# A change to a kernel

A Trainium2 kernel in raw Bass. Each change is traced through the code before it is run; then its result is given, and at the end why.

## The inputs

From the reference program:

~~~python
kernel_name = 'mk_dlrm_tower_d1_rec_r8_e086f3'
~~~

The reference program's inputs, by name, type and shape:

~~~text
dense_ctx: float32 [512, 16]
ids: int32 [512, 39]
tbl_0: float32 [125000, 16]
tbl_1: float32 [12500, 16]
tbl_2: float32 [12500, 16]
tbl_3: float32 [12500, 16]
tbl_4: float32 [1000, 16]
tbl_5: float32 [12500, 16]
tbl_6: float32 [1000, 16]
tbl_7: float32 [12500, 16]
tbl_8: float32 [125000, 16]
tbl_9: float32 [1250, 16]
tbl_10: float32 [1000, 16]
tbl_11: float32 [12500, 16]
tbl_12: float32 [1250, 16]
tbl_13: float32 [1250, 16]
tbl_14: float32 [1250, 16]
tbl_15: float32 [125000, 16]
tbl_16: float32 [1250, 16]
tbl_17: float32 [1250, 16]
tbl_18: float32 [1000, 16]
tbl_19: float32 [1250, 16]
tbl_20: float32 [1000, 16]
tbl_21: float32 [12500, 16]
tbl_22: float32 [12500, 16]
tbl_23: float32 [1250, 16]
tbl_24: float32 [1000, 16]
tbl_25: float32 [1250, 16]
tbl_26: float32 [12500, 16]
tbl_27: float32 [1000, 16]
tbl_28: float32 [1000, 16]
tbl_29: float32 [12500, 16]
tbl_30: float32 [12500, 16]
tbl_31: float32 [1250, 16]
tbl_32: float32 [12500, 16]
tbl_33: float32 [1000, 16]
tbl_34: float32 [12500, 16]
tbl_35: float32 [1000, 16]
tbl_36: float32 [12500, 16]
tbl_37: float32 [125000, 16]
tbl_38: float32 [1250, 16]
W_top1: float32 [400, 512]
b_top1: float32 [512]
W_top2: float32 [512, 256]
b_top2: float32 [256]
W_top3: float32 [256, 1]
L0_rec_f0: float32 [1521, 128]
L0_rec_f1: float32 [4992, 128]
L0_rec_f2: float32 [4992, 128]
~~~

## The kernel

This version passes the check below. Parts that the changes do not touch are left out, as marked.

~~~python
from contextlib import ExitStack
import numpy as np
import concourse.bass as bass
from concourse import mybir
BATCH, FIELDS, DIM, CROSS, CONTEXT = 512, 39, 16, 128, 16
HIDDEN1, HIDDEN2 = 512, 256
P = 128
GROUPS = P // FIELDS
GF = GROUPS * FIELDS
SPT = P // DIM
SPS = SPT * GROUPS
TILES = BATCH // SPT
STEPS = -(-TILES // GROUPS)
LAST_TILES = TILES - (STEPS - 1) * GROUPS
SHIFTS = (FIELDS + 1) // 2
PAIR_CHUNKS = -(-SHIFTS // GROUPS)
AGAIN = PAIR_CHUNKS * GROUPS - 1
FCOLS = FIELDS + 1
YF = 4
Y_CHUNKS = -(-FIELDS // YF)
Y_BANKS = 5
W1_PIECES = 6
W1_COLS = FIELDS * CROSS // W1_PIECES
FIRST_CHUNKS = 3
FIRST_GATHERS = -(-SPT // GROUPS)
FIRST_COLS = FIRST_GATHERS * GROUPS * DIM
FIRST_IDS = GROUPS * FIRST_GATHERS
WARM_UP = 23
SHIFTED = (FIELDS + PAIR_CHUNKS - 1) * GROUPS
S_BUFS = (PAIR_CHUNKS + 1) * GROUPS * P // BATCH
W2_FIELDS = 3
MLP_LOADS = 12
W2_WHOLE = 6
W2_EVERY = (FIELDS - W2_WHOLE) // W2_WHOLE
W2_LOADS = [W2_WHOLE // W2_FIELDS, 6, FIELDS // W2_FIELDS]
INIT_V, INIT_G, MULT_V, ADD_V, ADD_G = range(5)
KIND = [INIT_V, INIT_G, MULT_V, ADD_V, ADD_G, MULT_V, ADD_V, ADD_G, MULT_V, ADD_V]
SLOT = {c: i for i, c in enumerate(c for c in range(Y_CHUNKS) if KIND[c] in (ADD_V, ADD_G))}
def chunk_fields(c):
    return min(YF, FIELDS - c * YF)
PRODUCTS = sum(k != MULT_V for k in KIND)
PRODUCTS_TO = [sum(k != MULT_V for k in KIND[:c + 1]) for c in range(Y_CHUNKS)]
V_STEPS = [chunk_fields(c) if KIND[c] == MULT_V else 1 if KIND[c] == ADD_V else 0
           for c in range(Y_CHUNKS)]
V_OPS_TO = [sum(V_STEPS[:c + 1]) for c in range(Y_CHUNKS)]
V_OPS = V_OPS_TO[-1]
G_OPS_TO = [sum(k == ADD_G for k in KIND[:c + 1]) for c in range(Y_CHUNKS)]
G_OPS = G_OPS_TO[-1]
AT_ROWS = 2
AT_MULTIPLY = [2, 3, 5, 8, 11, 14, 17]
AT_SUM = [7, 10, 13, 16, 19, 22, 25]
AT_R0 = 29
AT_ROWS_FIRST = 16
AT_MULTIPLY_FIRST = [20, 21, 22, 23, 24, 25, 26]
AT_SUM_FIRST = [22, 23, 24, 25, 26, 27, 28]
AT_MULTIPLY_SECOND = [5, 6, 8, 10, 12, 14, 17]
AT_SUM_SECOND = [9, 11, 13, 15, 17, 20, 23]
FIRST_ADDS_AT = {5: 4, 8: 7}
TILE_ROWS_AT = {2: 1, 4: 2}
TILE_SPREAD_AT = {2: 1, 11: 2}
TILE_SPREAD_ON_AT = {3: 1, 12: 2}
TILE_PAIRS_AT = {3: 1, 13: 2}
TILE_PAIRS_ON_AT = {4: 1, 14: 2}
TILE_SUMS_AT = {6: 1, 15: 2}
TILE_SUMS_ON_AT = {7: 1, 17: 2}
def multiplies_at(s):
    if isinstance(s, int) and s < 2:
        return AT_MULTIPLY_SECOND if s else AT_MULTIPLY_FIRST
    return AT_MULTIPLY
def rows_at(s):
    return AT_ROWS_FIRST if isinstance(s, int) and s == 0 else AT_ROWS
def is_first(s):
    return isinstance(s, int) and s == 0
def sums_at(s):
    if isinstance(s, int) and s < 2:
        return AT_SUM_SECOND if s else AT_SUM_FIRST
    return AT_SUM
PAIR_BUFS = 3
GATHERS_BEGUN = 4
GATHERS_AT = [(4, 5), (6,), (7,), (0,), (1, 2), (3,)]
FIRST_GATHERS_AT = [
    [[(1, tuple(range(SPT)))], [], [(2, (0, 1, 2, 3))], [(2, (4, 5))], [(2, (6, 7))], []],
    [[(3, (0, 1))], [(3, (2, 3))], [(3, (4, 5))], [(3, (6, 7))], [(4, (0, 1))], [(4, (2, 3))]],
]
AT_FOLD, AT_X2 = 2, 3
AT_S = 8
R1_LATE = 2
def program(nc, ids, offsets, table, identity, spread, w0_upper, w0_lower, w1, w2, dense, wt1,
            wt1_context, bt1, wt2, bt2, wt3, out):
    f32, f32r, i32 = mybir.dt.float32, mybir.dt.float32r, mybir.dt.int32
    ALU, ACT, AX = mybir.AluOpType, mybir.ActivationFunctionType, mybir.AxisListType
    ctx = ExitStack()
    with ctx:
        def sb(name, shape, dtype):
            return ctx.enter_context(nc.sbuf_tensor(name, shape, dtype))
        def ps(name):
            return ctx.enter_context(nc.psum_tensor(name, [P, 512], f32))
        def sem(name):
            return ctx.enter_context(nc.semaphore(name))
        ids_sb = sb("ids_sb", [GF, FIRST_IDS + (STEPS - 1) * SPT], i32)
        rows_sb = sb("rows_sb", [GF, FIRST_IDS + (STEPS - 1) * SPT], i32)
        offsets_sb = sb("offsets_sb", [GF, 1], i32)
        identity_sb = sb("identity_sb", [GF, GF], f32)
        w0 = sb("w0", [GF, PAIR_CHUNKS * CROSS], f32)
        pairs = sb("pairs", [GF, PAIR_BUFS, GROUPS * P], f32)
        w1_hi = sb("w1_hi", [P, FIELDS * CROSS], f32r)
        with ExitStack() as until_layer_2:
            w1_lo = until_layer_2.enter_context(
                nc.sbuf_tensor("w1_lo", [P, FIELDS * CROSS], f32r))
        with ExitStack() as until_w2_rounded:
            w2_raw = until_w2_rounded.enter_context(
                nc.sbuf_tensor("w2_raw", [P, FIELDS * CROSS], f32))
        w2_lo = sb("w2_lo", [P, FIELDS * CROSS], f32r)
        w2_hi = w1_hi
        w2_whole = sb("w2_whole", [P, W2_WHOLE * CROSS], f32)
        wt1_sb = sb("wt1_sb", [P, 3, HIDDEN1], f32)
        wt1_context_raw = sb("wt1_context_raw", [3 * CONTEXT, HIDDEN1], f32)
        wt1_context_parts = sb("wt1_context_parts", [3 * CONTEXT, HIDDEN1], f32r)
        wt2_sb = sb("wt2_sb", [P, HIDDEN1 // P, HIDDEN2], f32)
        wt3_sb = sb("wt3_sb", [P, HIDDEN2 // P], f32)
        bt1_sb = sb("bt1_sb", [P, HIDDEN1 // P], f32)
        bt2_sb = sb("bt2_sb", [P, HIDDEN2 // P], f32)
        dense_raw = sb("dense_raw", [3 * CONTEXT, BATCH], f32)
        dense_parts = sb("dense_parts", [3 * CONTEXT, BATCH], f32r)
        rows_now = sb("rows_now", [GF, 2, SPT], i32)
        gathered = sb("gathered", [GF, 2, P], f32)
        x0_rows = sb("x0_rows", [P, 2, GROUPS, FCOLS], f32)
        x0_diag = sb("x0_diag", [P, 2, GROUPS, SPT * FCOLS], f32)
        x1_hi = sb("x1_hi", [P, 2, GROUPS * P], f32r)
# ... lines 130 to 136 left out
        with ExitStack() as until_rounded:
            S = until_rounded.enter_context(nc.sbuf_tensor("S", [P, FCOLS, BATCH], f32))
# ... lines 139 to 150 left out
        with ExitStack() as early:
            def sb_early(name, shape, dtype):
                return early.enter_context(nc.sbuf_tensor(name, shape, dtype))
# ... lines 154 to 157 left out
        h2 = acc_v
        free, cols = W2_WHOLE, HIDDEN1 // P * HIDDEN2 // BATCH
        wt2_hi, wt2_lo = [s_lo[:, free + i * cols:free + (i + 1) * cols, :].rearrange(
            "p f b -> p (f b)").rearrange("p (k m) -> p k m", m=HIDDEN2) for i in range(2)]
        wt1_hi, wt1_lo = [s_lo[:, free + 2 * cols + i, :] for i in range(2)]
        r2_hi, r2_lo = [s_lo[:, free + 2 * cols + 2 + i, :] for i in range(2)]
        h1_hi, h1_lo = [s_lo[:, free + 2 * cols + 4 + i * HIDDEN1 // P:
                             free + 2 * cols + 4 + (i + 1) * HIDDEN1 // P, :] for i in range(2)]
        LAYER_FIELDS = 2 * cols + 2
        y_sb = y_row[0:1, :]
# ... lines 168 to 172 left out
        scratch = [nc.dram_tensor(f"x0_scratch{i}", [FIELDS + AGAIN, GROUPS * P], f32).ap()
# ... lines 174 to 181 left out
        mlp_loaded = sem("mlp_loaded")
        w2_loaded = [sem(f"w2_loaded{i}") for i in range(len(W2_LOADS) - 1)]
        rows_known = sem("rows_known")
        rows_taken = sem("rows_taken")
# ... lines 186 to 216 left out
        s_hi_ready, s_lo_ready = sem("s_hi_ready"), sem("s_lo_ready")
        w2_hi_ready, w2_lo_ready = sem("w2_hi_ready"), sem("w2_lo_ready")
        s_used = sem("s_used")
        context_rounded, context_ready = sem("context_rounded"), sem("context_ready")
        r2_made = sem("r2_made")
        r2_hi_ready, r2_lo_ready = sem("r2_hi_ready"), sem("r2_lo_ready")
# ... lines 223 to 228 left out
        def loads_to(s):
            return s * 2 * 16 - 16
        def gathers_to(par, pair):
            return (pair + par) * SPT * 16
        def tile_parts(s):
            return s + GROUPS
        def writes_to(par, pair):
            return (pair + par) * 2 * 16
        def pair_rows(c):
            return GF
        def wait(engine, semaphore, value):
            if not isinstance(value, int) or value > 0:
                engine.wait_ge(semaphore, value)
        def y_bank(c):
            return y_ps[c % Y_BANKS]
        def rep_bank(t):
            return (y_ps[0] if t == 0 else s_ps)[0:GF, 0:P]
        def shifted_place(c):
            if c < FIRST_CHUNKS:
                return s_ps[0:GF, (c + 1) * P:(c + 2) * P]
            return rows_ps[0:GF, (c - FIRST_CHUNKS) * P:(c - FIRST_CHUNKS + 1) * P]
        def wait_chunk_used(engine, c, n):
            if KIND[c] == MULT_V:
                wait(engine, v_op, n * V_OPS + V_OPS_TO[c])
            else:
                wait(engine, prod_ready, n * PRODUCTS + PRODUCTS_TO[c])
        def tiles_of(s):
            return LAST_TILES if isinstance(s, int) and s == STEPS - 1 else GROUPS
        def has(s, ahead):
            return not isinstance(s, int) or s + ahead < STEPS
        def run_steps(engine, step, last_pairs=1):
            step(0, 0, 0)
            step(1, 1, 0)
            with engine.Fori(1, STEPS // 2 - last_pairs) as k:
                step(k * 2, 0, k)
                step(k * 2 + 1, 1, k)
            for s in range(STEPS - 2 * last_pairs, STEPS):
                step(s, s % 2, s // 2)
        block = ctx.enter_context(nc.Block())
        @block.sync
        def _(sp):
# ... lines 270 to 273 left out
            sp.dma_start(spread_sb, spread).then_inc(spread_loaded, 16)
            cols = W1_COLS
            for i in range(W1_PIECES):
                if i == 1:
                    sp.wait_ge(first_begun, 1)
                sp.dma_start(w1_raw[:, i * cols:(i + 1) * cols],
                             w1[:, i * cols:(i + 1) * cols]).then_inc(w1_loaded[i], 16)
            def load_later():
                for dst, src in ((wt1_sb[:, :, :], wt1), (wt2_sb[:, :, :], wt2),
                                 (wt3_sb[:, :], wt3), (bt1_sb[:, :], bt1), (bt2_sb[:, :], bt2),
                                 (w2_whole[:, :], w2[:, 0:W2_WHOLE * CROSS])):
                    sp.dma_start(dst, src).then_inc(mlp_loaded, 16)
                for i in range(3):
                    rows = slice(i * CONTEXT, (i + 1) * CONTEXT)
                    sp.dma_start(wt1_context_raw[rows, :], wt1_context).then_inc(mlp_loaded, 16)
                    sp.dma_start(dense_raw[rows, :], dense).then_inc(mlp_loaded, 16)
            def to_scratch_and_back(s, par, pair):
# ... lines 291 to 301 left out
                wait(sp, pairs_ready, (s - 1) * PAIR_CHUNKS)
                first = isinstance(s, int) and s == 1
                repeated = bass.AP(tensor=scratch[par].tensor, offset=0,
                                   ap=[[GROUPS * P, FIELDS], [0, GROUPS], [1, GROUPS * P]])
                sp.dma_start(x0_rep[:, :], repeated).then_inc(
                    x0_first_loaded if first else x0_loaded, 16)
                for begin, end in ((0, FIRST_CHUNKS), (FIRST_CHUNKS, PAIR_CHUNKS)) if first else (
                        (0, PAIR_CHUNKS),):
                    shifted = bass.AP(
                        tensor=scratch[par].tensor, offset=begin * GROUPS * P,
                        ap=[[GROUPS * P, FIELDS], [PAIR_CHUNKS * GROUPS * P, GROUPS],
                            [1, (end - begin) * GROUPS * P]])
                    sp.dma_start(x0_shifted[:, begin * GROUPS * P:end * GROUPS * P], shifted).then_inc(
                        x0_first_loaded if first and begin == 0 else x0_loaded, 16)
            def diag(s, par, pair):
                sp.wait_ge(rows_copied, tile_parts(s))
                sp.sem_inc(sp_waits_over, 1)
                wait(sp, s_made, (s - 1) * GROUPS)
                sp.sem_inc(sp_waits_over, 1)
                for b in range(SPT):
                    rows = slice(b * DIM, (b + 1) * DIM)
                    sp.dma_start(x0_diag[rows, par, :, b * FCOLS:(b + 1) * FCOLS],
                                 x0_rows[rows, par, :, :]).then_inc(diag_loaded[par], 16)
            sp.wait_ge(diag_cleared, 1)
            diag(0, 0, 0)
            to_scratch_and_back(1, 1, 0)
            diag(1, 1, 0)
            to_scratch_and_back(2, 0, 1)
            load_later()
            diag(2, 0, 1)
            to_scratch_and_back(3, 1, 1)
            with sp.Fori(2, STEPS // 2) as k:
                diag(k * 2 - 1, 1, k - 1)
                to_scratch_and_back(k * 2, 0, k)
                diag(k * 2, 0, k)
                to_scratch_and_back(k * 2 + 1, 1, k)
            diag(STEPS - 1, 1, STEPS // 2 - 1)
            sp.wait_ge(y_for_scalar, TILES * PRODUCTS)
            sp.wait_ge(y_for_vector, TILES * (Y_CHUNKS - PRODUCTS))
            for i in range(len(W2_LOADS) - 1):
                cols = slice(W2_LOADS[i] * W2_FIELDS * CROSS, W2_LOADS[i + 1] * W2_FIELDS * CROSS)
                sp.dma_start(w2_raw[:, cols], w2[:, cols]).then_inc(w2_loaded[i], 16)
            sp.wait_ge(y_ready, 1)
            sp.dma_start(out, y_sb[:, :]).then_inc(out_written, 16)
            sp.wait_ge(out_written, 16)
        @block.gpsimd
        def _(gp):
            def take_rows(s, par, pair):
                wait(gp, gather_done[par], gathers_to(par, pair - 1))
                gp.sem_inc(waits_over, 1)
                nc.gpsimd.tensor_copy(
                    rows_now[:, par, :],
                    rows_sb[:, bass.ds(s * SPT + FIRST_IDS - SPT, SPT)]).then_inc(rows_taken, 1)
            def gather(s, par, pair, which):
                gp.wait_ge(rows_taken, s)
                wait(gp, transposed, s - 2)
                wait(gp, scratch_written[par], writes_to(par, pair - 1))
                gp.sem_inc(waits_over, 1)
                for r in which:
                    nc.gpsimd.indirect_dma_start(
                        out=gathered[:, par, r * DIM:(r + 1) * DIM], out_offset=None, in_=table,
                        in_offset=bass.IndirectOffsetOnAxis(ap=rows_now[:, par, r:r + 1], axis=0),
                    ).then_inc(gather_done[par], 16)
            def add(s, par, t, c):
                n, tp = s * GROUPS + t, (par * GROUPS + t) % 2
                width = chunk_fields(c) * CROSS
                gp.wait_ge(prod_ready, n * PRODUCTS + PRODUCTS_TO[c])
                wait(gp, g_op, n * G_OPS + G_OPS_TO[c] - 1)
                nc.gpsimd.tensor_tensor(acc_g[:, tp, 0:width], acc_g[:, tp, 0:width],
                                        prod[:, SLOT[c], 0:width], ALU.add).then_inc(g_op, 1)
            def step(s, par, pair):
                for t in range(tiles_of(s)):
                    for i, c in enumerate(c for c in range(Y_CHUNKS) if KIND[c] == ADD_G):
                        if i < 2:
                            at = t * 2 + i
                            if isinstance(s, int) and s < 2:
                                for of, which in FIRST_GATHERS_AT[s][at]:
                                    if which[0] == 0:
                                        take_rows(of, of % 2, of // 2)
                                    gather(of, of % 2, of // 2, which)
                            elif GATHERS_AT[at][0] >= GATHERS_BEGUN:
                                if has(s, 2):
                                    gather(s + 2, par, pair + 1, GATHERS_AT[at])
                            elif has(s, 3):
                                if GATHERS_AT[at][0] == 0:
                                    take_rows(s + 3, 1 - par, pair + 1 + par)
                                gather(s + 3, 1 - par, pair + 1 + par, GATHERS_AT[at])
                        if not is_first(s) or t > 0:
                            add(s, par, t, c)
            gp.wait_ge(ids_loaded, 32)
            nc.gpsimd.tensor_tensor(rows_sb[:, :], ids_sb[:, :],
                                    offsets_sb[:, :].to_broadcast(
                                        [GF, FIRST_IDS + (STEPS - 1) * SPT]),
                                    ALU.add).then_inc(rows_known, 1)
            gp.wait_ge(rows_known, 1)
            for r in range(FIRST_IDS):
                nc.gpsimd.indirect_dma_start(
                    out=first_gathered[:, r * DIM:(r + 1) * DIM], out_offset=None, in_=table,
                    in_offset=bass.IndirectOffsetOnAxis(ap=rows_sb[:, r:r + 1], axis=0),
                ).then_inc(first_done[r // FIRST_GATHERS], 16)
                if r == FIRST_GATHERS - 1:
                    gp.sem_inc(first_begun, 1)
            run_steps(gp, step, 2)
            for i in range(W2_LOADS[0], FIELDS // W2_FIELDS):
                cols = slice(i * W2_FIELDS * CROSS, (i + 1) * W2_FIELDS * CROSS)
                gp.wait_ge(w2_hi_ready, i - W2_LOADS[0] + 1)
                nc.gpsimd.tensor_tensor(
                    w2_lo[:, cols], w2_raw[:, cols],
                    w2_hi[:, cols], ALU.subtract).then_inc(w2_lo_ready, 1)
        @block.scalar
        def _(act):
            def copy_rows(s, par, pair):
                tiles = tiles_of(s)
                act.wait_ge(transposed, s)
                wait(act, v_op, (s - 1) * GROUPS * V_OPS)
                wait(act, diag_loaded[par], pair * SPT * 16)
                nc.scalar.activation(
                    x0_rows[:, par, 0:tiles, 0:FIELDS],
                    rows_ps[:, 0:GF].rearrange("p (f t) -> p t f", t=GROUPS)[:, 0:tiles, :],
                    ACT.Copy).then_inc(rows_copied, 1)
            def round_x1(s, par):
                width = tiles_of(s) * P
                act.wait_ge(pairs_used, s * PAIR_CHUNKS)
                nc.scalar.activation(x1_hi[:, par, 0:width], x1_ps[:, 0:width],
                                     ACT.Copy).then_inc(x1_hi_ready, 1)
            def copy_rep(t):
                act.wait_ge(x0_spread, t * 3 + (1 if t == 0 else 2))
                wait(act, first_pairs, t * 2)
                nc.scalar.activation(first_rep, rep_bank(t), ACT.Copy).then_inc(rep_ready, 1)
            def copy_tile_rows(t):
                act.wait_ge(transposed_first, t + 1)
                nc.scalar.activation(x0_rows[:, 0, t, 0:FIELDS],
                                     x1_ps[:, GROUPS * P:GROUPS * P + FIELDS],
                                     ACT.Copy).then_inc(rows_copied, 1)
            def round_tile(t):
                act.wait_ge(first_summed, t + 1)
                cols = slice(t * P, (t + 1) * P)
                nc.scalar.activation(x1_hi[:, 0, cols], x1_ps[:, cols],
                                     ACT.Copy).then_inc(x1_hi_ready, 1)
            def copy_s(s, t):
                n = s * GROUPS + t
                act.wait_ge(s_made, n + 1)
                nc.scalar.activation(
                    S[:, :, bass.ds(s * SPS + t * SPT, SPT)],
                    s_ps[:, 0:SPT * FCOLS].rearrange("p (b f) -> p f b", f=FCOLS),
                    ACT.Copy).then_inc(s_copied, 1)
            def multiply(s, par, t, c):
                n, tp = s * GROUPS + t, (par * GROUPS + t) % 2
                act.wait_ge(y_for_scalar, n * PRODUCTS + PRODUCTS_TO[c])
                if KIND[c] in (INIT_V, INIT_G):
                    wait(act, x2_ready, n - 1)
                    into = (acc_v if KIND[c] == INIT_V else acc_g)[:, tp, :]
                else:
                    if KIND[c] == ADD_V:
                        wait(act, v_op, (n - 1) * V_OPS + V_OPS_TO[c])
                    else:
                        wait(act, g_op, (n - 1) * G_OPS + G_OPS_TO[c])
                    into = prod[:, SLOT[c], :]
                for i in range(chunk_fields(c)):
                    f = c * YF + i
                    last = nc.scalar.activation(
                        into[:, i * CROSS:(i + 1) * CROSS],
                        y_bank(c)[:, i * CROSS:(i + 1) * CROSS], ACT.Copy,
                        scale=x0_rows[:, par, t, f:f + 1])
                last.then_inc(prod_ready, 1)
            def step(s, par, pair):
                if not is_first(s):
                    act.wait_ge(rows_copied, tile_parts(s))
                for t in range(tiles_of(s)):
                    if is_first(s):
                        act.wait_ge(rows_copied, t + 1)
                    for c in range(Y_CHUNKS):
                        at = t * Y_CHUNKS + c
                        if KIND[c] != MULT_V:
                            multiply(s, par, t, c)
                        if is_first(s):
                            if at in TILE_ROWS_AT:
                                copy_tile_rows(TILE_ROWS_AT[at])
                            if at in TILE_SPREAD_AT:
                                copy_rep(TILE_SPREAD_AT[at])
                            if at in TILE_SUMS_ON_AT:
                                round_tile(TILE_SUMS_ON_AT[at])
                        if has(s, 1):
                            if at == rows_at(s):
                                copy_rows(s + 1, 1 - par, pair + par)
                            if at == sums_at(s)[-1]:
                                round_x1(s + 1, 1 - par)
                        if c == AT_S:
                            if t > 0:
                                copy_s(s, t - 1)
                            elif not isinstance(s, int) or s > 0:
                                copy_s(s - 1, GROUPS - 1)
            nc.scalar.dma_start(offsets_sb[:, :], offsets).then_inc(ids_loaded, 16)
            def round_w1(i):
                cols = slice(i * W1_COLS, (i + 1) * W1_COLS)
                act.wait_ge(w1_loaded[i], 16)
                nc.scalar.activation(w1_hi[:, cols], w1_raw[:, cols],
                                     ACT.Copy).then_inc(w1_hi_ready, 1)
            round_w1(0)
            copy_rep(0)
            act.wait_ge(ones_set, 1)
            copy_tile_rows(0)
            round_w1(1)
            round_tile(0)
# ... lines 506 to 508 left out
            def round_w2(i):
                cols = slice(i * W2_FIELDS * CROSS, (i + 1) * W2_FIELDS * CROSS)
                if i in W2_LOADS:
                    act.wait_ge(w2_loaded[W2_LOADS.index(i)], 16)
                nc.scalar.activation(w2_hi[:, cols], w2_raw[:, cols],
                                     ACT.Copy).then_inc(w2_hi_ready, 1)
            act.wait_ge(mlp_loaded, MLP_LOADS * 16)
            nc.scalar.activation(wt1_context_parts[:, :], wt1_context_raw[:, :],
# ... lines 517 to 521 left out
            act.wait_ge(s_copied, TILES)
            for f in range(W2_WHOLE, FIELDS):
                i = f - W2_WHOLE
                wait(act, s_used, i - S_BUFS + 1)
                nc.scalar.activation(s_hi[:, i % S_BUFS, :], S[:, f, :],
                                     ACT.Copy).then_inc(s_hi_ready, 1)
                if i == 0:
                    round_w2(W2_LOADS[0])
                if f % W2_FIELDS == 1 and f // W2_FIELDS + 1 < FIELDS // W2_FIELDS:
                    round_w2(f // W2_FIELDS + 1)
            act.wait_ge(mlp_loaded, MLP_LOADS * 16)
            act.wait_ge(s_used, LAYER_FIELDS)
# ... lines 534 to 542 left out
            nc.scalar.activation(h2[:, 0, :], h2_ps[0][:, :], ACT.Relu,
                                 bias=bt2_sb[:, 0:1]).then_inc(h2_ready[0], 1)
        @block.vector
        def _(dve):
            def multiply_pairs(s, par, c):
                width, rows, buf = tiles_of(s) * P, pair_rows(c), c % PAIR_BUFS
                begin = c * GROUPS * P
                shifted = x0_shifted[0:rows, begin:begin + width]
                if isinstance(s, int) and s == 1 and c < FIRST_CHUNKS:
                    dve.wait_ge(x0_first_loaded, 2 * 16)
                else:
                    dve.wait_ge(x0_loaded, loads_to(s))
                if c >= PAIR_BUFS:
                    dve.wait_ge(pairs_used, (s - 1) * PAIR_CHUNKS + c - PAIR_BUFS + 1)
                elif isinstance(s, int) and s == 1:
                    dve.wait_ge(first_summed, GROUPS)
                else:
                    dve.wait_ge(pairs_used, (s - 2) * PAIR_CHUNKS + max(
                        i for i in range(PAIR_CHUNKS) if i % PAIR_BUFS == c) + 1)
                nc.vector.tensor_tensor(pairs[0:rows, buf, 0:width], x0_rep[0:rows, 0:width],
                                        shifted, ALU.mult).then_inc(pairs_ready, 1)
            def expand_tile(t):
                dve.wait_ge(first_done[t], FIRST_GATHERS * 16)
                shape = [GF, FIRST_GATHERS, GROUPS, DIM]
                into = by_tile[:, t * FIRST_COLS:(t + 1) * FIRST_COLS]
                rows = first_gathered[:, t * FIRST_GATHERS * DIM:(t + 1) * FIRST_GATHERS * DIM]
                nc.vector.tensor_tensor(
                    into.rearrange("p (g j d) -> p g j d", g=FIRST_GATHERS, j=GROUPS),
                    rows.rearrange("p (g d) -> p g d", d=DIM).unsqueeze(2).to_broadcast(shape),
                    group_mask.unsqueeze(1).unsqueeze(3).to_broadcast(shape),
                    ALU.mult).then_inc(by_tile_ready, 1)
            def multiply_tile(t, begin, end):
                dve.wait_ge(rep_ready, t + 1)
                dve.wait_ge(x0_spread, t * 3 + (2 if begin == 0 else 3))
                wait(dve, first_summed, t)
                bank = s_ps[0:GF, P:4 * P] if begin == 0 else rows_ps[0:GF, :]
                count = end - begin
                nc.vector.tensor_tensor(
                    pairs_flat[:, begin * P:end * P].rearrange("p (c w) -> p c w", w=P),
                    bank.rearrange("p (c w) -> p c w", w=P),
                    first_rep.unsqueeze(1).to_broadcast([GF, count, P]),
                    ALU.mult).then_inc(first_pairs, 1)
            def rest_of_tile(t):
                cols = slice(t * P, (t + 1) * P)
                dve.wait_ge(x1_hi_ready, t + 1)
                nc.vector.tensor_tensor(x1_lo[:, 0, cols], x1_ps[:, cols], x1_hi[:, 0, cols],
                                        ALU.subtract).then_inc(x1_lo_ready, 1)
            def sum_tile(t):
                nc.vector.tensor_reduce(
                    r0[:, t * SPT:(t + 1) * SPT],
                    x1_ps[:, t * P:(t + 1) * P].rearrange("p (b d) -> p b d", d=DIM),
                    axis=AX.X, op=ALU.add).then_inc(r0_ready, 1)
            def rest_of_x1(s, par):
                width = tiles_of(s) * P
                dve.wait_ge(x1_hi_ready, tile_parts(s))
                nc.vector.tensor_tensor(x1_lo[:, par, 0:width], x1_ps[:, 0:width],
                                        x1_hi[:, par, 0:width], ALU.subtract).then_inc(x1_lo_ready, 1)
            def sum_x1(s, par):
                tiles = tiles_of(s)
                nc.vector.tensor_reduce(
                    r0[:, bass.ds(s * SPS, tiles * SPT)],
                    x1_ps[:, 0:tiles * P].rearrange("p (b d) -> p b d", d=DIM),
                    axis=AX.X, op=ALU.add).then_inc(r0_ready, 1)
            def steps_on(lane, c):
                before = max((i for i in range(c) if V_STEPS[i]), default=None)
                if before is None:
                    return 0
                done = lane + 1 if KIND[before] == MULT_V else 1
                return V_OPS_TO[before] - V_STEPS[before] + done
            def accumulate(s, par, t, c):
                n, tp = s * GROUPS + t, (par * GROUPS + t) % 2
                if KIND[c] == MULT_V:
                    dve.wait_ge(y_for_vector, n * (Y_CHUNKS - PRODUCTS) + c + 1 - PRODUCTS_TO[c])
                    dve.wait_ge(prod_ready, n * PRODUCTS + PRODUCTS_TO[0])
                    for i in range(chunk_fields(c)):
                        f, lane = c * YF + i, acc_v[:, tp, i * CROSS:(i + 1) * CROSS]
                        if steps_on(i, c):
                            dve.wait_ge(v_op, n * V_OPS + steps_on(i, c))
                        nc.vector.scalar_tensor_tensor(
                            lane, y_bank(c)[:, i * CROSS:(i + 1) * CROSS],
                            x0_rows[:, par, t, f:f + 1], lane, ALU.mult, ALU.add).then_inc(v_op, 1)
                else:
                    dve.wait_ge(prod_ready, n * PRODUCTS + PRODUCTS_TO[c])
                    lanes = slice(0, chunk_fields(c) * CROSS)
                    dve.wait_ge(v_op, n * V_OPS + steps_on(chunk_fields(c) - 1, c))
                    nc.vector.tensor_tensor(acc_v[:, tp, lanes], acc_v[:, tp, lanes],
                                            prod[:, SLOT[c], lanes], ALU.add).then_inc(v_op, 1)
            def add_product(c):
                width = chunk_fields(c) * CROSS
                dve.wait_ge(prod_ready, PRODUCTS_TO[c])
                wait(dve, g_op, G_OPS_TO[c] - 1)
                nc.vector.tensor_tensor(acc_g[:, 0, 0:width], acc_g[:, 0, 0:width],
                                        prod[:, SLOT[c], 0:width], ALU.add).then_inc(g_op, 1)
            def merge(n, tp):
                dve.wait_ge(v_op, (n + 1) * V_OPS)
                dve.wait_ge(g_op, (n + 1) * G_OPS)
                nc.vector.tensor_tensor(acc_v[:, tp, :], acc_v[:, tp, :], acc_g[:, tp, :],
                                        ALU.add).then_inc(folded, 1)
            def fold(n, tp):
                dve.wait_ge(folded, n * 2 + 1)
                nc.vector.tensor_tensor(acc_v[:, tp, 0:2 * CROSS], acc_v[:, tp, 0:2 * CROSS],
                                        acc_v[:, tp, 2 * CROSS:4 * CROSS], ALU.add).then_inc(folded, 1)
            def make_x2(n, tp):
                dve.wait_ge(folded, n * 2 + 2)
                wait(dve, s_made, n - 1)
                nc.vector.tensor_tensor(x2[:, tp, :], acc_v[:, tp, 0:CROSS],
                                        acc_v[:, tp, CROSS:2 * CROSS], ALU.add).then_inc(x2_ready, 1)
            def rest_of_w1(i):
                cols = slice(i * W1_COLS, (i + 1) * W1_COLS)
                dve.wait_ge(w1_hi_ready, i + 1)
                nc.vector.tensor_tensor(w1_lo[:, cols], w1_raw[:, cols], w1_hi[:, cols],
                                        ALU.subtract).then_inc(w1_lo_ready, 1)
            def step(s, par, pair):
                if not is_first(s):
                    dve.wait_ge(rows_copied, tile_parts(s))
                for t in range(tiles_of(s)):
                    if is_first(s):
                        dve.wait_ge(rows_copied, t + 1)
                    for c in range(Y_CHUNKS):
                        at = t * Y_CHUNKS + c
                        if KIND[c] in (MULT_V, ADD_V):
                            accumulate(s, par, t, c)
                        if is_first(s):
                            if at in TILE_PAIRS_AT:
                                multiply_tile(TILE_PAIRS_AT[at], 0, FIRST_CHUNKS)
                            if at in TILE_PAIRS_ON_AT:
                                multiply_tile(TILE_PAIRS_ON_AT[at], FIRST_CHUNKS, PAIR_CHUNKS)
                            if at in FIRST_ADDS_AT:
                                add_product(FIRST_ADDS_AT[at])
                            if at in TILE_SUMS_ON_AT:
                                rest_of_tile(TILE_SUMS_ON_AT[at])
                                sum_tile(TILE_SUMS_ON_AT[at])
                        n, before = s * GROUPS + t, (par * GROUPS + t + 1) % 2
                        if c == AT_FOLD and (t or not isinstance(s, int) or s):
                            fold(n - 1, before)
                        if c == AT_X2 and (t or not isinstance(s, int) or s):
                            make_x2(n - 1, before)
                        if has(s, 1):
                            if at in multiplies_at(s):
                                multiply_pairs(s + 1, 1 - par, multiplies_at(s).index(at))
                            if at == sums_at(s)[-1]:
                                rest_of_x1(s + 1, 1 - par)
                            if at == AT_R0:
                                sum_x1(s + 1, 1 - par)
                    merge(n, (par * GROUPS + t) % 2)
            nc.vector.memset(x0_rows[:, :, :, FIELDS:FCOLS], 1.0).then_inc(ones_set, 1)
            nc.vector.memset(x0_diag[:, :, :, :], 0.0).then_inc(diag_cleared, 1)
            dve.wait_ge(w0_loaded, 32)
            nc.vector.tensor_tensor(w0[:, :], w0_raw[0], w0_raw[1], ALU.add).then_inc(w0_ready, 1)
            dve.wait_ge(spread_loaded, 16)
            expand_tile(0)
            rest_of_w1(0)
            multiply_tile(0, 0, FIRST_CHUNKS)
            multiply_tile(0, FIRST_CHUNKS, PAIR_CHUNKS)
            rest_of_tile(0)
            rest_of_w1(1)
            sum_tile(0)
            rest_of_w1(2)
            expand_tile(1)
            for i in range(3, W1_PIECES):
                rest_of_w1(i)
            expand_tile(2)
            run_steps(dve, step)
            fold(TILES - 1, (TILES - 1) % 2)
            make_x2(TILES - 1, (TILES - 1) % 2)
            dve.wait_ge(context_rounded, 2)
            for raw, parts, lo in ((wt1_context_raw, wt1_context_parts, slice(0, CONTEXT)),
                                   (dense_raw, dense_parts, slice(2 * CONTEXT, 3 * CONTEXT))):
                nc.vector.tensor_tensor(parts[lo, :], raw[lo, :], parts[lo, :],
                                        ALU.subtract).then_inc(context_ready, 1)
            for f in range(W2_WHOLE, FIELDS):
                i = f - W2_WHOLE
                dve.wait_ge(s_hi_ready, i + 1)
                nc.vector.tensor_tensor(s_lo[:, f, :], S[:, f, :], s_hi[:, i % S_BUFS, :],
                                        ALU.subtract).then_inc(s_lo_ready, 1)
            dve.wait_ge(wt_hi_ready, 1)
            nc.vector.tensor_tensor(wt2_lo, wt2_sb[:, :, :], wt2_hi,
                                    ALU.subtract).then_inc(wt_lo_ready, 1)
            dve.wait_ge(wt_hi_ready, 2)
            nc.vector.tensor_tensor(wt1_lo, wt1_sb[:, 2, :], wt1_hi,
                                    ALU.subtract).then_inc(wt_lo_ready, 1)
            dve.wait_ge(r2_hi_ready, 1)
            nc.vector.tensor_tensor(r2_lo, r2_ps[:, :], r2_hi,
                                    ALU.subtract).then_inc(r2_lo_ready, 1)
            dve.wait_ge(mlp_loaded, MLP_LOADS * 16)
            for m in range(HIDDEN1 // P):
                dve.wait_ge(h1_hi_ready, m + 1)
                nc.vector.tensor_scalar(h1[:, m, :], h_ps[m][:, :], bt1_sb[:, m:m + 1], 0.0,
                                        ALU.add, ALU.max).then_inc(h1_whole, 1)
                dve.wait_ge(h1_whole, m + 1)
                nc.vector.tensor_tensor(h1_lo[:, m, :], h1[:, m, :], h1_hi[:, m, :],
                                        ALU.subtract).then_inc(h1_lo_ready, 1)
            dve.wait_ge(h2_made, 2)
            nc.vector.tensor_scalar(h2[:, 1, :], h2_ps[1][:, :], bt2_sb[:, 1:2], 0.0,
                                    ALU.add, ALU.max).then_inc(h2_ready[1], 1)
            dve.wait_ge(y_made, 1)
            nc.vector.tensor_copy(y_sb[:, :], s_ps[0:1, :]).then_inc(y_ready, 1)
        @block.tensor
        def _(pe):
            mm = nc.tensor.matmul
            def transpose_rows(s, par, pair):
                pe.wait_ge(gather_done[par], gathers_to(par, pair))
                if isinstance(s, int) and s == 1:
                    pe.wait_ge(first_pairs, GROUPS * 2)
                else:
                    pe.wait_ge(rows_copied, tile_parts(s - 1))
                nc.tensor.transpose(rows_ps[:, 0:GF], gathered[:, par, :],
                                    identity_sb[:, :]).then_inc(transposed, 1)
            def sum_pairs(s, par, c):
                width, rows, i = tiles_of(s) * P, pair_rows(c), (s - 1) * PAIR_CHUNKS + c
                if c == 0:
                    pe.wait_ge(r0_ready, tile_parts(s - 1))
                out, buf = x1_ps[:, 0:width], c % PAIR_BUFS
                w = slice(c * CROSS, (c + 1) * CROSS)
                first, final = c == 0, c == PAIR_CHUNKS - 1
                pe.wait_ge(pairs_ready, i + 1)
                mm(out, w0[0:rows, w], pairs[0:rows, buf, 0:width], start=first,
                   stop=final).then_inc(pairs_used, 1)
            def y_chunk(s, par, t, c):
                n, width = s * GROUPS + t, chunk_fields(c) * CROSS
                if c >= Y_BANKS:
                    wait_chunk_used(pe, c - Y_BANKS, n)
                elif not isinstance(n, int) or n > 0:
                    wait_chunk_used(pe, c + Y_CHUNKS - Y_BANKS, n - 1)
                if isinstance(s, int) and s == 0 and t == 0:
                    pe.wait_ge(w1_lo_ready, -(-(c * YF * CROSS + width) // W1_COLS))
                y = y_bank(c)[:, 0:width]
                w = slice(c * YF * CROSS, c * YF * CROSS + width)
                hi, lo = x1_hi[:, par, t * P:(t + 1) * P], x1_lo[:, par, t * P:(t + 1) * P]
                mm(y, hi, w1_hi[:, w], start=True, stop=False)
                mm(y, hi, w1_lo[:, w], start=False, stop=False)
                mm(y, lo, w1_hi[:, w], start=False, stop=True).then_inc(
                    y_for_vector if KIND[c] == MULT_V else y_for_scalar, 1)
            def make_s(s, par, pair, t):
                n, tp = s * GROUPS + t, (par * GROUPS + t) % 2
                pe.wait_ge(x2_ready, n + 1)
                pe.wait_ge(diag_loaded[par], (pair + 1) * SPT * 16)
                wait(pe, s_copied, n)
                if isinstance(n, int) and n == 0:
                    pe.wait_ge(first_pairs, GROUPS * 2 - 1)
                mm(s_ps[:, 0:SPT * FCOLS], x2[:, tp, :], x0_diag[:, par, t, :],
                   start=True, stop=True).then_inc(s_made, 1)
            def step(s, par, pair):
                if not is_first(s):
                    pe.wait_ge(x1_hi_ready, tile_parts(s))
                    pe.wait_ge(x1_lo_ready, tile_parts(s))
                for t in range(tiles_of(s)):
                    if is_first(s):
                        pe.wait_ge(x1_hi_ready, t + 1)
                        pe.wait_ge(x1_lo_ready, t + 1)
                    for c in range(Y_CHUNKS):
                        at = t * Y_CHUNKS + c
                        y_chunk(s, par, t, c)
                        if is_first(s):
                            if at in TILE_ROWS_AT:
                                tile_rows(TILE_ROWS_AT[at])
                            if at in TILE_SPREAD_AT:
                                repeat_tile(TILE_SPREAD_AT[at])
                                shift_tile(TILE_SPREAD_AT[at], 0, FIRST_CHUNKS)
                            if at in TILE_SPREAD_ON_AT:
                                shift_tile(TILE_SPREAD_ON_AT[at], FIRST_CHUNKS, PAIR_CHUNKS)
                            if at in TILE_SUMS_AT:
                                sum_tile_pairs(TILE_SUMS_AT[at], 0, FIRST_CHUNKS)
                            if at in TILE_SUMS_ON_AT:
                                sum_tile_pairs(TILE_SUMS_ON_AT[at], FIRST_CHUNKS, PAIR_CHUNKS)
                        if has(s, 1):
                            if at == rows_at(s):
                                transpose_rows(s + 1, 1 - par, pair + par)
                            if at in sums_at(s):
                                sum_pairs(s + 1, 1 - par, sums_at(s).index(at))
                        if c == AT_S:
# ... lines 814 to 817 left out
            def tile_cols(t):
                return by_tile[:, t * FIRST_COLS:t * FIRST_COLS + P]
            def tile_rows(t):
                pe.wait_ge(by_tile_ready, t + 1)
                wait(pe, rows_copied, t)
                if t > 0:
                    pe.wait_ge(r0_ready, 1)
                mm(x1_ps[:, GROUPS * P:GROUPS * P + FIELDS], tile_cols(t),
                   repeated_to[:, 0:GF:GROUPS], start=True, stop=True).then_inc(transposed_first, 1)
            def repeat_tile(t):
                if t > 0:
                    pe.wait_ge(first_pairs, t * 2 - 1)
                mm(rep_bank(t), repeated_to, tile_cols(t), start=True,
                   stop=True).then_inc(x0_spread, 1)
            def shift_tile(t, begin, end):
                wait(pe, first_pairs, t * 2 - 1 if begin == 0 else t * 2)
                for c in range(begin, end):
                    last = mm(shifted_place(c), shifted_to[:, c * GROUPS:c * GROUPS + GF],
                              tile_cols(t), start=True, stop=True)
                last.then_inc(x0_spread, 1)
# ... lines 838 to 863 left out
            def units_of(m):
                return slice(m * P, (m + 1) * P)
            def hidden_from_r0(m):
                mm(h_ps[m][:, :], wt1_sb[:, 0, units_of(m)], r0[:, :], start=True, stop=False)
            def hidden_from_r1(m):
                mm(h_ps[m][:, :], wt1_sb[:, 1, units_of(m)], S[:, FIELDS, :], start=False, stop=False)
# ... lines 870 to 884 left out
            for m in range(R1_LATE):
                hidden_from_r1(m)
            for f in range(W2_WHOLE, FIELDS):
                i, w = f - W2_WHOLE, slice(f * CROSS, (f + 1) * CROSS)
                pe.wait_ge(s_lo_ready, i + 1)
                pe.wait_ge(w2_lo_ready, i // W2_FIELDS + 1)
                mm(r2_ps[:, :], w2_hi[:, w], s_hi[:, i % S_BUFS, :], start=i == 0, stop=False)
                mm(r2_ps[:, :], w2_lo[:, w], s_hi[:, i % S_BUFS, :], start=False, stop=False)
                last = mm(r2_ps[:, :], w2_hi[:, w], s_lo[:, f, :],
                          start=False, stop=f == FIELDS - 1)
                last.then_inc(r2_made if f == FIELDS - 1 else s_used, 1)
                if i % W2_EVERY == W2_EVERY - 1:
                    whole = i // W2_EVERY
                    mm(r2_ps[:, :], w2_whole[:, whole * CROSS:(whole + 1) * CROSS], S[:, whole, :],
                       start=False, stop=False)
            for m in range(R1_LATE, HIDDEN1 // P):
                hidden_from_r1(m)
            def hidden_from_r2(m, rest):
                if rest:
                    mm(h_ps[m][:, :], wt1_hi[:, units_of(m)], r2_lo, start=False,
                       stop=True).then_inc(h1_made, 1)
                else:
                    mm(h_ps[m][:, :], wt1_hi[:, units_of(m)], r2_hi, start=False, stop=False)
                    mm(h_ps[m][:, :], wt1_lo[:, units_of(m)], r2_hi, start=False, stop=False)
# ... lines 909 to 936 left out
def pair_layout(w0):
    w0 = w0.reshape(FIELDS, FIELDS, CROSS)
    upper = np.zeros((FIELDS, GROUPS, PAIR_CHUNKS, CROSS), np.float32)
    lower = np.zeros((FIELDS, GROUPS, PAIR_CHUNKS, CROSS), np.float32)
    f = np.arange(FIELDS)
    for s in range(SHIFTS):
        j, c = s // PAIR_CHUNKS, s % PAIR_CHUNKS
        upper[:, j, c] = w0[f, (f + s) % FIELDS]
        if s:
            lower[:, j, c] = w0[(f + s) % FIELDS, f]
    return upper.reshape(GF, -1), lower.reshape(GF, -1)
def kernel(**inputs):
# ... lines 949 to 968 left out
    def by_g(w):
        return w.reshape(FIELDS, CROSS, CROSS).transpose(1, 0, 2)
# ... lines 971 to 991 left out
    args = [nc.dram_tensor(k, v.shape, mybir.dt.from_np(v.dtype), kind="ExternalInput").ap()
            for k, v in arrays.items()]
    out = nc.dram_tensor("out_y", (1, BATCH), mybir.dt.float32, kind="ExternalOutput").ap()
# ... lines 995 to 998 left out
~~~

## The check

Each version is built for the chip and then run in the instruction-level simulator with its race detector on. The run must end, and the outputs must be finite and agree with the reference within bounds. A version can fail by a data race, a semaphore race, a deadlock, NaN or inf, wrong values, a read of memory that it has not written, or a refusal by the build. The simulator fills memory that was never written with NaN and refuses most reads of bytes that still belong to an earlier tile.

## Change 1, to the kernel above

~~~diff
--- before.py
+++ after.py
@@ -30,8 +30,8 @@
 S_BUFS = (PAIR_CHUNKS + 1) * GROUPS * P // BATCH
 W2_FIELDS = 3
 MLP_LOADS = 12
-W2_WHOLE = 6
-W2_EVERY = (FIELDS - W2_WHOLE) // W2_WHOLE
+W2_WHOLE = 3
+W2_EVERY = (FIELDS - W2_WHOLE - 1) // W2_WHOLE
 W2_LOADS = [W2_WHOLE // W2_FIELDS, 6, FIELDS // W2_FIELDS]
 INIT_V, INIT_G, MULT_V, ADD_V, ADD_G = range(5)
 KIND = [INIT_V, INIT_G, MULT_V, ADD_V, ADD_G, MULT_V, ADD_V, ADD_G, MULT_V, ADD_V]
@@ -402,12 +402,6 @@
                 if r == FIRST_GATHERS - 1:
                     gp.sem_inc(first_begun, 1)
             run_steps(gp, step, 2)
-            for i in range(W2_LOADS[0], FIELDS // W2_FIELDS):
-                cols = slice(i * W2_FIELDS * CROSS, (i + 1) * W2_FIELDS * CROSS)
-                gp.wait_ge(w2_hi_ready, i - W2_LOADS[0] + 1)
-                nc.gpsimd.tensor_tensor(
-                    w2_lo[:, cols], w2_raw[:, cols],
-                    w2_hi[:, cols], ALU.subtract).then_inc(w2_lo_ready, 1)
         @block.scalar
         def _(act):
             def copy_rows(s, par, pair):
@@ -710,11 +704,20 @@
                                    (dense_raw, dense_parts, slice(2 * CONTEXT, 3 * CONTEXT))):
                 nc.vector.tensor_tensor(parts[lo, :], raw[lo, :], parts[lo, :],
                                         ALU.subtract).then_inc(context_ready, 1)
+            def rest_of_w2(i):
+                cols = slice(i * W2_FIELDS * CROSS, (i + 1) * W2_FIELDS * CROSS)
+                dve.wait_ge(w2_hi_ready, i - W2_LOADS[0] + 1)
+                nc.vector.tensor_tensor(w2_lo[:, cols], w2_raw[:, cols], w2_hi[:, cols],
+                                        ALU.subtract).then_inc(w2_lo_ready, 1)
             for f in range(W2_WHOLE, FIELDS):
                 i = f - W2_WHOLE
                 dve.wait_ge(s_hi_ready, i + 1)
                 nc.vector.tensor_tensor(s_lo[:, f, :], S[:, f, :], s_hi[:, i % S_BUFS, :],
                                         ALU.subtract).then_inc(s_lo_ready, 1)
+                if i == 0:
+                    rest_of_w2(W2_LOADS[0])
+                if f % W2_FIELDS == 2 and f // W2_FIELDS + 1 < FIELDS // W2_FIELDS:
+                    rest_of_w2(f // W2_FIELDS + 1)
             dve.wait_ge(wt_hi_ready, 1)
             nc.vector.tensor_tensor(wt2_lo, wt2_sb[:, :, :], wt2_hi,
                                     ALU.subtract).then_inc(wt_lo_ready, 1)
~~~

### Trace

1. Diff in order.
 - Constants: `W2_WHOLE` goes from 6 to 3, and `W2_EVERY` becomes (39-3-1)//3 = 11. `W2_LOADS` becomes [1, 6, 13]. These touch `w2_whole`, `free`, the `w2_raw` DMA columns and every loop starting at `W2_WHOLE`.
 - gpsimd: the tail loop is removed. It read `w2_raw` and `w2_hi`, wrote `w2_lo`, waited on `w2_hi_ready` and incremented `w2_lo_ready`.
 - vector: `rest_of_w2` is added with the same operands and semaphores, called inside the `s_lo` loop.

2. Derived numbers. GROUPS = 3, SHIFTS = 20, PAIR_CHUNKS = 7, so S_BUFS = 8*3*128//512 = 6. Field loops now run f = 3..38, i = 0..35. `w2_whole` shrinks to 384 columns, so space falls by 1536 bytes per partition.

3. Loads of w2. `W2_LOADS[i] * W2_FIELDS * CROSS` gives columns 384..2304 for load 0 (blocks 1 to 5) and 2304..4992 for load 1 (blocks 6 to 12). `w2_whole` takes `w2[:, 0:384]`, fields 0..2. Every field is covered once. MLP_LOADS stays at 6 + 6 = 12.

4. Scalar rounding. At i = 0 (f = 3) comes `round_w2(1)`, whose index is in `W2_LOADS`, so it waits on `w2_loaded[0]`. Then `f % 3 == 1`: f=4 gives block 2, f=7 block 3, f=16 block 6 with its wait on `w2_loaded[1]`, f=34 block 12. f=37 fails `13 < 13`. Blocks 1..12 appear once each in order, so `w2_hi_ready` equals the block number.

5. Vector remainders. f=3 gives `rest_of_w2(1)` waiting for 1-1+1 = 1. f=5 gives block 2 waiting for 2; f=20 gives block 7 waiting for 7; f=35 gives block 12 waiting for 12; f=38 gives none. There are twelve increments, and each wait names exactly the block just rounded.

6. Tensor side. The wait is `w2_lo_ready, i // W2_FIELDS + 1`. Fields 3..5 need 1 (block 1), f=6 needs 2, f=21 (i=18) needs 7, f=38 (i=35) needs 12. Block f//3 is 1 + i//3, so value and block agree at all trips.

7. Can the new vector waits close a cycle with the ring of six `s_hi` slots? Vector at f=5 needs block 2, which scalar rounds at f=4. Scalar at i waits for `s_used >= i-5`. In general vector at f=3k+2 needs a block rounded after scalar's f=3k+1, for which scalar needs `s_used` at 3k-7; those fields' `s_lo` and w2 blocks precede this point on vector. Last case: f=35 needs scalar's f=34 (i=31), requiring `s_used` 26, so fields to 28, whose block 9 was made at vector f=26. Progress is always possible.

8. Did the removed gpsimd loop carry another order? Its only wait was on `w2_hi_ready`, and that wait is in `rest_of_w2`. Its earlier work on `acc_g` is covered for vector by `merge`, which waits on `g_op`. Only vector now increments `w2_lo_ready` among printed lines, and its queue order plus increasing values leaves a single meaning for each wait.

9. Memory under `w2_lo`. `w2_raw` and `w2_lo` are each allocated after a scope that has closed, that of `w1_lo` and that of `w2_raw`, which points to one region: the remainder is written in place over `w2_raw`. Can it destroy raw bytes before scalar reads them? Scalar's read of that block is what raises `w2_hi_ready`, and columns are disjoint between blocks. Older readers of `w1_lo` are tensor's y matmuls; SP waits `y_for_scalar, TILES * PRODUCTS` and `y_for_vector` before the load, scalar waits for the load, vector for scalar. The chain holds for `w1_hi` beneath `w2_hi` too.

10. Operand legality. The new instruction is a vector `tensor_tensor` of f32 and f32r SBUF tensors from partition 0 into f32r, the same form as `rest_of_w1`. Both inputs start in one quadrant, so the hang the Trainium skill describes for differing quadrants has no instruction A here. The neighbours on vector write `s_lo` and read `s_hi`, with no shared bytes, so no same-engine wait is missing between them and the new instruction.

11. Accumulation group in `r2_ps`. `i % 11 == 10` fires at i = 10, 21, 32 with whole = 0, 1, 2. All three fall after `start` at i=0 and before `stop` at i=35; 35 % 11 = 2 adds nothing after `r2_made`. Without the -1 the period would be 12 and i=35 would fire after the stop; the constant avoids that. All 39 fields contribute.

12. If `s_lo` overlays `S` (allocation lines left out), fields 0..2 must survive as raw f32 until i=32. `s_lo` is written only for f >= 3. `S[:, FIELDS, :]`, index 39, is untouched too.

13. Layer views in `s_lo` with free = 3, cols = 2: `wt2_hi` 3:5, `wt2_lo` 5:7, `wt1_hi` 7, `wt1_lo` 8, `r2_hi` 9, `r2_lo` 10, `h1_hi` 11:15, `h1_lo` 15:19. Are they written while r2 still reads? Scalar waits `s_used, LAYER_FIELDS` = 6, which means f = 3..8 are consumed, exactly the six weight planes. Vector's `wt2_lo` and `wt1_lo` follow `wt_hi_ready`. `r2_lo` needs `r2_hi_ready`, and the scalar lines before it are left out; planes 9 and up are inside the field loop as before, shifted by 3 with it.

14. The placement of `h1` is left out, so whether it touches planes 3..5 cannot be read. No printed line puts it there.

15. Numerics. Fields 3..5 move from a full f32 product to three f32r products, hi*hi, lo*hi and hi*lo, as all later fields have. The dropped lo*lo term is tiny, and the subtraction is the same operation on another engine.

16. Weighing. No fault was met. The riskiest new access is vector's in-place write of `w2_lo` over `w2_raw`, closed by `dve.wait_ge(w2_hi_ready, i - W2_LOADS[0] + 1)`. The remaining exposure is unseen layout built around six whole planes. The forecast is that the version will pass.

Verdict before the run: it passes the check (chance of passing: 90 in 100).

### Result

The version passed the check.

## Why change 1 passed

A near version failed with a data race:

~~~text
PsumBankConflict: PSUM bank conflict (core 0): Activation READ(y_ps0) and the earlier PE WRITE(y_ps0) both use PSUM bank 0, partitions 0-31, and nothing orders them: the earlier instruction is PE instruction #2344 and engine Activation is only synchronized with PE instructions through #2343.
Prior Instruction I-4646 :  PE Matmult out=[dt.float32@y_ps0_set:[[512, 128], [1, 512]]] in=[dt.float32@S_set+1024:[[20480, 128], [1, 512]], dt.float32@w2_whole_set+256:[[384, 128], [1, 128]]] start_tensor_calc=False stop_tensor_calc=False tile_size=(128, 128) tile_position=(0, 0) 
[cut]
~~~

From that version to this one:

~~~diff
--- before.py
+++ after.py
@@ -32,5 +32,5 @@
 MLP_LOADS = 12
 W2_WHOLE = 3
-W2_EVERY = (FIELDS - W2_WHOLE) // W2_WHOLE
+W2_EVERY = (FIELDS - W2_WHOLE - 1) // W2_WHOLE
 W2_LOADS = [W2_WHOLE // W2_FIELDS, 6, FIELDS // W2_FIELDS]
 INIT_V, INIT_G, MULT_V, ADD_V, ADD_G = range(5)
~~~

The fragile spot is where the whole-field matmul falls in the tensor engine's r2 loop. `last.then_inc(r2_made if f == FIELDS - 1 else s_used, 1)` comes before `if i % W2_EVERY == W2_EVERY - 1:`, so a whole-field matmul on the final trip (i = 35) is issued after the increment that announces r2.

Here `W2_EVERY = (FIELDS - W2_WHOLE - 1) // W2_WHOLE` gives 35 // 3 = 11. The extra matmuls come at i = 10, 21 and 32, all before `r2_made`, and `whole` takes 0, 1 and 2.

The near version has 36 // 3 = 12, so they come at 11, 23 and 35. Its message names that last one: `S_set+1024` is 2 * 512 and `w2_whole_set+256` is 2 * 128, so whole = 2. PE #2344 carries no increment, and Activation is synchronized only through #2343, likely the final `last`. The scalar lines that read `r2_ps` are left out.

The rule comes from the code and the message: a signal covers its own matmul and earlier ones, not a later write. The PSUM page adds that a TensorE write and a ScalarE access meeting in one bank and quadrant are a hardware error on the chip.

The moved remainders hold through `dve.wait_ge(w2_hi_ready, i - W2_LOADS[0] + 1)`.

The trace in hindsight. The forecast was right. Step 11 decided it: it ran the period by hand, found 10, 21 and 32, and predicted that without the -1 "i=35 would fire after the stop", which is the matmul in the near version's message. Steps 4 to 7 recount correctly: twelve blocks, 1 to 12, each rounded once and given its remainder once, with the ring of six slots never closing a cycle.

Steps 12, 13 and 14 rest partly on left-out allocation or scalar lines and say so or hedge it. The pass settles, for the simulator, the doubt in step 14 about `h1` and the one about a layout built around six whole planes. What the chip does is not run.

To carry over. When a constant that sets how often extra matmuls enter an accumulation loop changes, compute the last trip on which they fire and check that it precedes the matmul whose increment releases the bank's reader.
